# A change to a kernel

A Trainium2 kernel in raw Bass. Each change is traced through the code before it is run; then its result is given, and at the end why.

## The inputs

From the reference program:

~~~python
kernel_name = 'mk_prb_d1_jaxref_r8_77c25b'
~~~

The reference program's inputs, by name, type and shape:

~~~text
L0_attn_source: float32 [32, 256, 128]
L0_attn_Wq: float32 [16, 128, 64]
L0_attn_bq: float32 [16, 64]
L0_attn_Wk: float32 [16, 128, 64]
L0_attn_bk: float32 [16, 64]
L0_attn_Wv: float32 [16, 128, 64]
L0_attn_bv: float32 [16, 64]
L0_attn_Wc: float32 [1024, 128]
L0_attn_bc: float32 [128]
L0_ffn_gate_w: float32 [8, 128]
L0_ffn_gate_b: float32 [8]
L0_ffn_w1: float32 [8, 256, 128]
L0_ffn_b1: float32 [8, 256]
L0_ffn_w3: float32 [8, 256, 128]
L0_ffn_b3: float32 [8, 256]
L0_ffn_w2: float32 [8, 128, 128]
L0_ffn_b2: float32 [8, 128]
L0_ffn_sw1: float32 [256, 128]
L0_ffn_sb1: float32 [256]
L0_ffn_sw3: float32 [256, 128]
L0_ffn_sb3: float32 [256]
L0_ffn_sw2: float32 [128, 128]
L0_ffn_sb2: float32 [128]
~~~

## The kernel

This version passes the check below. Parts that the changes do not touch are left out, as marked.

~~~python
from contextlib import ExitStack
import numpy as np
import concourse.bass as bass
from concourse import mybir
ALU = mybir.AluOpType
ACT = mybir.ActivationFunctionType
AX = mybir.AxisListType
F32 = mybir.dt.float32
F32R = mybir.dt.float32r
I32 = mybir.dt.int32
U32 = mybir.dt.uint32
P = 128
# ... lines 13 to 21 left out
GROUP = 4
# ... lines 23 to 67 left out
def build(nc, source, Wq, bq, Wk, bk, Wv, bv, Wc, bc, gate_w, gate_b, w1, b1, w3, b3, w2, b2,
# ... lines 69 to 72 left out
    TILES = B * KT
    TOKENS = TILES * P
    GROUPS = TILES // GROUP
# ... lines 76 to 86 left out
    STATS_FIRST = 3
    STATS_PARTS = [slice(0, 2 * GROUP * STATS_FIRST), slice(2 * GROUP * STATS_FIRST, TILES)]
    SMALL, CONSTS = 7, 7
    RT_CHOSEN, RT_COUNTED, RT_STEPS = 25, 37, 52
    x_rows = source.rearrange("b l d -> (b l) d")
# ... lines 92 to 98 left out
    with ctx:
# ... lines 100 to 103 left out
        def sem(name):
            return ctx.enter_context(nc.semaphore(name))
# ... lines 106 to 109 left out
        before = sb("before", [P, P], F32R)
# ... lines 111 to 128 left out
        xs = sb("xs", [P, XS, 2 * GROUP, P])
        stats = sb("stats", [P, XS, 2 * GROUP, 6])
        moments = sb("moments", [P, TILES, 2])
        rstd = sb("rstd", [P, TILES])
        xg = sb("xg", [P, 2, GROUP, P])
        xnT = [sb(f"xnT{part}", [P, 2, GROUP * P], F32R) for part in range(2)]
# ... lines 135 to 160 left out
        qk = sb("qk", [P, 2, 2, L])
        masked_s = sb("masked_s", [P, 2, 2, SW])
        probs = sb("probs", [P, 2, 2, SW])
        neg_max = sb("neg_max", [P, 2, 2, KT])
        denom = sb("denom", [P, 2, KT, 2])
        rdenom = sb("rdenom", [P, 2, KT, 2])
        vb = sb("vb", [P, KT, 2 * P])
        vs = sb("vs", [P, 2, KT, P])
        headsT = sb("headsT", [P, 2, L])
        slot = sb("slot", [P, R_PER_SEQ, 2], I32)
        xu = sb("xu", [P, 2, P])
        xuT = [sb(f"xuT{part}", [P, 2, P], F32R) for part in range(2)]
        hb = sb("hb", [P, 4 * P])
        hgl = sb("hgl", [P, 2, 2 * P])
        gmin = sb("gmin", [P, 2, P])
        lclip = sb("lclip", [P, 2, P])
        th = sb("th", [P, 2, P])
        tg = sb("tg", [P, 2, P])
        act_a = sb("act_a", [P, 2, P])
        aT = sb("aT", [P, 2, P])
        yu = sb("yu", [P, 2, P])
        p_qk, p_v, p_s0, p_s1, p_o, p_acc, p_h, p_t = [ps(n) for n in
            ("p_qk", "p_v", "p_s0", "p_s1", "p_o", "p_acc", "p_h", "p_t")]
        p_s = [p_s0, p_s1]
        zeroed = sem("zeroed")
        zeroed_dve = sem("zeroed_dve")
        consts = sem("consts")
        bias_raw_in = sem("bias_raw_in")
        bias_hi = sem("bias_hi")
        bias_lo = sem("bias_lo")
        bias_in = sem("bias_in")
        bias_ordered = sem("bias_ordered")
        bias_in_dram = sem("bias_in_dram")
        b13_in = [sem(f"b13_in_{name}") for name in ("shared", "routed")]
        small_in = sem("small_in")
        raw_qkv_in = sem("raw_qkv_in")
        raw_13_in = [sem(f"raw_13_in{i}") for i in range(2)]
        raw_w2_in = sem("raw_w2_in")
        first_raw_in = sem("first_raw_in")
        wT_done = sem("wT_done")
        w2T_done = sem("w2T_done")
        gate_hi = sem("gate_hi")
        w2T_ready = sem("w2T_ready")
        wT_hi = sem("wT_hi")
        wT_lo = sem("wT_lo")
        qkv_hi = sem("qkv_hi")
        weights_ready = sem("weights_ready")
        sum_init = sem("sum_init")
        slots_init = sem("slots_init")
        xs_in = [sem(f"xs_in{i}") for i in range(XS)]
        stats_done = sem("stats_done")
        moments_done = sem("moments_done")
# ... lines 213 to 219 stand in the diff
        xnT_lo = sem("xnT_lo")
        xnT_stored = [sem(f"xnT_stored{i}") for i in range(2)]
        gate_done = sem("gate_done")
        logits_ready = sem("logits_ready")
        rt = sem("rt")
        gate_sub = sem("gate_sub")
        gate_exp = sem("gate_exp")
        counted = sem("counted")
        scattered = [sem(f"scattered{h}") for h in range(HALVES)]
        slots_in = [sem(f"slots_in{h}") for h in range(HALVES)]
        first_xT = sem("first_xT")
        xT_in = [sem(f"xT_in{i}") for i in range(2)]
        qk_proj = sem("qk_proj")
        qk_ready = sem("qk_ready")
        scores_done = sem("scores_done")
        masked = sem("masked")
        probs_ready = sem("probs_ready")
        rdenom_done = sem("rdenom_done")
        v_proj = sem("v_proj")
        v_biased = sem("v_biased")
        v_scaled = sem("v_scaled")
        av_done = sem("av_done")
        heads_ready = sem("heads_ready")
        wc_done = sem("wc_done")
        y_ready = sem("y_ready")
        added = sem("added")
        slot_ready = sem("slot_ready")
        xu_in = [sem(f"xu_in{i}") for i in range(2)]
        xuT_done = sem("xuT_done")
        xuT_hi = sem("xuT_hi")
        xuT_lo = sem("xuT_lo")
        h_done = sem("h_done")
        h_biased = sem("h_biased")
        hgl_done = sem("hgl_done")
        g_ready = sem("g_ready")
        l_ready = sem("l_ready")
        tanh_done = sem("tanh_done")
        tg_done = sem("tg_done")
        a_ready = sem("a_ready")
        aT_done = sem("aT_done")
        aT_ready = sem("aT_ready")
        yu_done = sem("yu_done")
        yu_ready = sem("yu_ready")
        out_stored = sem("out_stored")
        waits_apart = sem("waits_apart")
        def apart(eng):
            eng.sem_inc(waits_apart, 1)
        def unit(b, s):
            return Unit(b, s, B)
        def group_at(b, s, late):
            if not is_int(b):
                return None
            k = STEPS * b + s - late
            g = k // 2 + 1
            return g if k >= 0 and k % 2 == 0 and g < GROUPS else None
        def half_at(b, s, late):
            if not is_int(b):
                return None
            for h in range(HALVES):
                if STEPS * b + s == 2 * (GROUPS // HALVES * (h + 1) - 2) + 3 + late:
                    return h
            return None
        def w13_raw(e):
            return raw[:, 3 if e == E else 2 + e % 2, 0:4 * P].rearrange("p (w u d) -> p w u d", w=2, u=2)
        w2_raw = raw[:, 0, :].rearrange("p (e f) -> p e f", e=E)
        sw2_raw, gate_raw = raw_first[:, 0, :], raw_first[0:E, 1, :]
        def stats_at(b, s):
            k = STEPS * b + s if is_int(b) else 0
            return STATS_FIRST + k // 2 if k % 2 and k // 2 < GROUPS // 2 - STATS_FIRST else None
        w13_steps = (3, 4, 6, 11, 12, 14, 19, 20)
        def w13_at(b, s):
            return w13_steps.index(STEPS * b + s) if is_int(b) and STEPS * b + s in w13_steps else None
# ... lines 292 to 297 stand in the diff
                for par in range(2):
                    sequence(i, par)
            with eng.Fori(FIRST_R // 2 + 1, END_R // 2) as i:
                for par in range(2):
                    sequence(i, par)
            for i in range(END_R // 2, B // 2):
                for par in range(2):
# ... lines 305 to 310 stand in the diff
                sp.dma_start(raw13[w * NE + E:w * NE + NE, :], shared.rearrange("(a f) -> a f", a=1)).then_inc(bias_raw_in, 16)
            sp.dma_start(raw2[0:E, :], b2).then_inc(bias_raw_in, 16)
            sp.dma_start(raw2[E:NE, :], sb2.rearrange("(a f) -> a f", a=1)).then_inc(bias_raw_in, 16)
            for i, w in enumerate((Wq, Wk, Wv)):
                sp.dma_start(raw[:, i, :].rearrange("p (h k) -> p h k", h=H), w.rearrange("h d k -> d h k")).then_inc(raw_qkv_in, 16)
            def load_w13(e):
                for w, (routed, shared) in enumerate(((w1, sw1), (w3, sw3))):
                    src = routed[e] if e < E else shared
                    sp.dma_start(w13_raw(e)[:, w], src.rearrange("(u p) d -> p u d", p=P)).then_inc(raw_13_in[1 if e == E else e % 2], 16)
            load_w13(E)
            sp.dma_start(sw2_raw, sw2).then_inc(first_raw_in, 16)
            sp.dma_start(gate_raw, gate_w).then_inc(first_raw_in, 16)
            sp.dma_start(wc[:, :, :], Wc.rearrange("(c p) n -> p c n", p=P)).then_inc(small_in, 16)
            for j, bias in enumerate((bq, bk)):
                sp.dma_start(bqk[:, j, :], bias.rearrange("(c u) k -> (u k) c", u=2), allow_slow_non_contiguous=True).then_inc(small_in, 16)
            sp.dma_start(gate_bb[:, :], gate_b.rearrange("(a e) -> a e", a=1).to_broadcast([P, E])).then_inc(small_in, 16)
# ... lines 327 to 335 stand in the diff
                sp.dma_start(bias_dram[:, w, :], bias13[w * NE:(w + 1) * NE, :]).then_inc(bias_in_dram, 16)
            def spread_bias(e0, e1):
                src = bias_dram[e0:e1].rearrange("e w f -> (e w f)").rearrange("(a n) -> a n", a=1)
                sp.dma_start(b13[:, e0 * 4 * P:e1 * 4 * P], src.to_broadcast([P, (e1 - e0) * 4 * P])).then_inc(b13_in[e0 == 0], 16)
            sp.wait_ge(zeroed, 1)
            sp.wait_ge(bias_hi, 1)
            sp.wait_ge(bias_lo, 1)
            for part, row in enumerate((0, 32)):
                sp.dma_start(b2r[row:row + 1, :].bitcast(F32).rearrange("p (e d) -> p e d", e=NE), bias2[1 + part][:, :].bitcast(F32)).then_inc(bias_in, 16)
            sp.wait_ge(bias_in_dram, 32)
            spread_bias(E, NE)
            sp.wait_ge(zeroed_dve, 1)
# ... lines 348 to 354 stand in the diff
                for part in range(2):
                    n = GROUP // KT
                    dst = xnT_dram[g * n:(g + 1) * n].rearrange("s p (a l) -> p s a l", a=2)[:, :, part]
                    sp.dma_start(dst, xnT[part][:, g % 2].bitcast(F32).rearrange("p (s l) -> p s l", l=L)).then_inc(xnT_stored[g % 2], 16)
            def load_seq(b, par):
                sp.dma_start(xT[par][:, :, :].bitcast(F32).rearrange("p a l -> p (a l)"),
                             xnT_dram[bass.ds(b, 1)].rearrange("s p n -> (s p) n")).then_inc(xT_in[par], 16)
            def copy_out(lo, hi):
                def rows(t):
                    return t[lo:hi].rearrange("(a r) d -> a (r d)", a=P)
                sp.dma_start(rows(out_rows), rows(sum_dram)).then_inc(out_stored, 16)
            def load_slots(h):
                sp.wait_ge(scattered[h], 16 * 2 * HT)
                sp.dma_start(slots[:, h * RT:(h + 1) * RT, :].rearrange("p j c -> p (j c)"),
                             slots_dram[h].rearrange("(p j) c -> p (j c)", p=P)).then_inc(slots_in[h], 16)
            sp.wait_ge(weights_ready, 2)
            load_w13(0)
            sp.dma_start(w2_raw, w2.rearrange("e d f -> d e f")).then_inc(raw_w2_in, 16)
            sp.wait_ge(wT_done, 1)
            load_w13(1)
            store_xn(0)
            store_xnT(0)
            def init_sum(k):
                lo, hi = k * TOKENS // 4, (k + 1) * TOKENS // 4
                sp.dma_start(sum_dram[lo:hi].rearrange("(a r) d -> a (r d)", a=P), x_rows[lo:hi].rearrange("(a r) d -> a (r d)", a=P)).then_inc(sum_init, 16)
            for b in range(FIRST_R):
                for s in range(STEPS):
                    g = group_at(b, s, 0)
                    if g is not None:
                        if g + 1 < GROUPS:
                            sp.wait_ge(xnT_done, g)
                            sp.wait_ge(xn_stored[(g - 1) % 2], 16 * ((g - 1) // 2 + 1))
                            load_x(g + 1)
                        store_xn(g)
                    g = group_at(b, s, 1)
                    if g is not None:
                        store_xnT(g)
                    if STEPS * b + s in range(6, 10):
                        init_sum(STEPS * b + s - 6)
                    if STEPS * b + s == 16:
                        spread_bias(0, E)
                    e = w13_at(b, s)
                    if e is not None and e + 2 < E:
                        sp.wait_ge(wT_done, e + 2)
                        load_w13(e + 2)
                    h = half_at(b, s, SCATTERS_LATE + SCATTER_STEPS)
                    if h is not None:
                        load_slots(h)
                sp.wait_ge(v_proj, PAIRS // 2 * (b + 1))
                g = (b + 2) // (GROUP // KT)
                sp.wait_ge(xnT_stored[g % 2], 32 * (g // 2 + 1))
                load_seq(b + 2, b % 2)
            def reload(i0, i1):
                with sp.Fori(i0, i1) as i:
                    for par in range(2):
                        sp.wait_ge(v_proj, PAIRS // 2 * (2 * i + par + 1))
                        apart(sp)
                        load_seq(2 * i + par + 2, par)
            last = RT - 1
            done_in = FIRST_R + last // R_PER_SEQ
            need = max(add_index_of_tile(done_in, last % R_PER_SEQ), add_index_of_seq(HALF_SEQS - 1)) + 1
            reload(FIRST_R // 2, FIRST_R // 2 + 1)
            load_slots(HALVES - 1)
            reload(FIRST_R // 2 + 1, done_in // 2 + 1)
            sp.wait_ge(added, 16 * need)
            copy_out(0, TOKENS // HALVES)
            reload(done_in // 2 + 1, B // 2 - 1)
            sp.wait_ge(added, 16 * (add_index_of_seq(END_R - 1) + 1))
            copy_out(TOKENS // HALVES, END_R * L)
            sp.wait_ge(added, 16 * (add_index_of_seq(B - 1) + 1))
            copy_out(END_R * L, TOKENS)
            sp.wait_ge(out_stored, 48)
        @block.gpsimd
        def _(pool):
            pool.memset(b2r[:, :].bitcast(F32), 0.0).then_inc(zeroed, 1)
            pool.memset(ident[:, :], 0.0).then_inc(zeroed, 1)
            pool.memset(mask[:, :], 0.0).then_inc(zeroed, 1)
            pool.memset(before_f[:, :], 1.0).then_inc(zeroed, 1)
            pool.wait_ge(zeroed, 4)
            pool.affine_select(out=ident[:, :], in_=ident[:, :], compare_op=ALU.not_equal, fill=1.0, base=0,
                               pattern=[[-1, P]], channel_multiplier=1).then_inc(consts, 1)
            pool.affine_select(out=mask[:, 0:P], in_=mask[:, 0:P], compare_op=ALU.is_ge, fill=MASKED, base=0,
                               pattern=[[1, P]], channel_multiplier=-1).then_inc(consts, 1)
            pool.affine_select(out=before_f[:, :], in_=before_f[:, :], compare_op=ALU.is_ge, fill=0.0,
                               base=-1, pattern=[[1, P]], channel_multiplier=-1).then_inc(consts, 1)
            pool.iota(token_no[:, :], [[P, TILES]], base=0, channel_multiplier=1).then_inc(consts, 1)
            pool.iota(tile_no[:, :], [[1, RT]], base=0, channel_multiplier=0,
                      allow_small_or_imprecise_dtypes=True).then_inc(consts, 1)
            empty = slots[:, 0:RT, :]
            pool.iota(empty[:, :, 0], [[0, RT]], base=TOKENS, channel_multiplier=1).then_inc(consts, 1)
            pool.memset(empty[:, :, 1], 0).then_inc(consts, 1)
# ... lines 446 to 459 stand in the diff
                    pool.wait_ge(rt, RT_STEPS * (h + 1))
                late = max(part - first, 0)
                n0 = (part - late) * SCATTERS + late * SCATTERS // 2
                n1 = n0 + (SCATTERS // 2 if part >= first else SCATTERS)
                for n in range(n0, min(n1, 2 * HT)):
                    c, t = divmod(n, HT)
                    pool.indirect_dma_start(
                        out=slots_dram[h][:, :], out_offset=bass.IndirectOffsetOnAxis(ap=slot_row[:, h, c, t:t + 1], axis=0),
                        in_=pairs[:, h, c, t, :], in_offset=None).then_inc(scattered[h], 16)
            def gather(u):
                if is_int(u.r) and u.r in (0, RT):
                    pool.wait_ge(slots_in[u.r // RT], 16)
                if not is_int(u.r) and u.j == 0:
                    pool.wait_ge(slots_in[HALVES - 1], 16)
                if not is_int(u.r) or u.r >= R_PER_SEQ:
                    pool.wait_ge(added, 16 * (add_index_of_tile(u.b - 1, u.j) + 1))
                pool.tensor_copy(slot[:, u.j, :], slots[:, bass.ds(u.r, 1), :].rearrange("p a c -> p (a c)")).then_inc(slot_ready, 1)
                if not is_int(u.r) or u.r >= 2:
                    pool.wait_ge(xuT_done, u.r - 1)
                    apart(pool)
                pool.wait_ge(slot_ready, u.r + 1)
                apart(pool)
                pool.indirect_dma_start(out=xu[:, u.j % 2, :], out_offset=None, in_=xn_dram[:, :],
                                        in_offset=bass.IndirectOffsetOnAxis(ap=slot[:, u.j, 0:1].bitcast(U32), axis=0)).then_inc(xu_in[u.j % 2], 16)
            def before_add(n):
                if is_int(n) and n == 0:
                    pool.wait_ge(sum_init, 16 * 6)
                else:
                    pool.wait_ge(added, 16 * n)
                    apart(pool)
            def add_tile(u):
                pool.wait_ge(yu_ready, u.r + 1)
                apart(pool)
                before_add(add_index_of_tile(u.b, u.j))
                pool.indirect_dma_start(out=sum_dram[:, :], out_offset=bass.IndirectOffsetOnAxis(ap=slot[:, u.j, 0:1].bitcast(U32), axis=0),
                                        in_=yu[:, u.q, :], in_offset=None, compute_op=ALU.add).then_inc(added, 16)
            def add_seq(b, par):
                pool.wait_ge(y_ready, b + 1)
                apart(pool)
                before_add(add_index_of_seq(b))
                pool.dma_start(sum_dram[bass.ds(b * L, L)].rearrange("(t p) d -> p t d", p=P), yout[par][:, :, :],
                               accum_op=ALU.add).then_inc(added, 16)
            def sequence(i, par):
                b = 2 * i + par
# ... lines 504 to 510 stand in the diff
                    u = unit(b, s - 3)
                    if u.routed:
                        add_tile(u)
                    if s == 3 and not (is_int(b) and b == 0):
                        add_seq(b - 1, 1 - par)
                    for part in range(2 * SCATTER_STEPS):
# ... lines 517 to 523 stand in the diff
        def _(act):
            def load_stats(g):
                if g >= XS:
                    act.wait_ge(stats_done, g - XS + 1)
                act.dma_start(xs[:, g % XS], x_rows[g * 2 * GROUP * P:(g + 1) * 2 * GROUP * P].rearrange("(t p) d -> p t d", p=P)).then_inc(xs_in[g % XS], 16)
            def split_w13(e, bank):
                act.wait_ge(wT_done, 1 if e == E else e + 2)
                for w in range(2):
                    ins = act.activation(w13[0][:, (4 * e + 2 * w) * P:(4 * e + 2 * w + 2) * P].rearrange("p (two j) -> p two j", two=2),
                                         bank[:, 2 * P * w:2 * P * (w + 1)].rearrange("p (j two) -> p two j", two=2), ACT.Copy)
                ins.then_inc(wT_hi, 1)
            def halve_w2(e, n, bank, k):
                act.wait_ge(w2T_done, k)
                act.activation(w2T[:, e * P:(e + n) * P], bank[:, 0:n * P], ACT.Copy, scale=0.5).then_inc(w2T_ready, 1)
            def take_root(part):
                act.wait_ge(moments_done, part + 1)
                cols = STATS_PARTS[part]
                act.activation(rstd[:, cols], rstd[:, cols], ACT.Sqrt).then_inc(std_done, 1)
            for g in range(XS + STATS_FIRST):
                load_stats(g)
            take_root(0)
            act.wait_ge(raw_qkv_in, 48)
            for i in range(3):
                act.activation(wqkv[0][:, i, :], raw[:, i, :], ACT.Copy).then_inc(qkv_hi, 1)
            split_w13(E, p_s[0])
            halve_w2(E, 1, p_h, 1)
            act.activation(gateT[0][:, :], p_h[:, P:P + E], ACT.Copy).then_inc(gate_hi, 1)
            def split_xnT(g):
                act.wait_ge(xnT_done, g + 1)
                if g >= 2:
                    act.wait_ge(xnT_stored[g % 2], 32 * (g // 2))
                act.activation(xnT[0][:, g % 2, :], p_t[:, :], ACT.Copy).then_inc(xnT_hi, 1)
            def copy_logits(g):
                act.wait_ge(gate_done, g + 1)
                act.activation(logits[:, g * GROUP:(g + 1) * GROUP, :].rearrange("p t e -> p (t e)"), p_t[:, 0:GROUP * E],
                               ACT.Copy).then_inc(logits_ready, 1)
            def qk_evac(b, p):
                act.wait_ge(qk_proj, PAIRS * b + p + 1)
                for j in range(2):
                    ins = act.activation(qk[:, p % 2, j, :], p_qk[:, j * L:(j + 1) * L], ACT.Identity, bias=bqk[:, j, p:p + 1])
                ins.then_inc(qk_ready, 1)
            def exps(b, p, hh):
                if hh == 0 and not (is_int(b) and b == 0 and p < 2):
                    act.wait_ge(av_done, PAIRS * b + p - 1)
                act.wait_ge(masked, 2 * (PAIRS * b + p) + hh + 1)
                for kt in range(KT):
                    cols = slice(QOFF[kt], QOFF[kt] + QCOLS[kt])
                    ins = act.activation(probs[:, p % 2, hh, cols], masked_s[:, p % 2, hh, cols], ACT.Exp,
                                         bias=neg_max[:, p % 2, hh, kt:kt + 1], scale=-1.0,
                                         accum_out=denom[:, p % 2, kt, hh:hh + 1])
                ins.then_inc(probs_ready, 1)
            def heads_evac(b, p):
                act.wait_ge(av_done, PAIRS * b + p + 1)
# ... lines 577 to 614 left out
                    if s + 1 < STEPS and u.routed:
                        split_xu(u)
                    if unit(b, s - 2).routed:
                        weigh(unit(b, s - 2))
                    g = group_at(b, s, 1)
                    if g is not None:
                        split_xnT(g)
                    g = group_at(b, s, 2)
                    if g is not None:
                        copy_logits(g)
                    g = stats_at(b, s)
                    if g is not None and g + XS < GROUPS // 2:
                        load_stats(g + XS)
                    if g == GROUPS // 2 - 1:
                        take_root(1)
                    h = half_at(b, s, 2)
                    if h is not None:
                        act.wait_ge(gate_sub, h + 1)
                        act.activation(score[:, :, :], score[:, :, :], ACT.Exp).then_inc(gate_exp, 1)
            split_xnT(0)
            act.wait_ge(xnT_hi, 1)
            for par in range(2):
                act.activation(xT[par][:, 0, :], xnT[0][:, 0, par * L:(par + 1) * L].bitcast(F32), ACT.Copy).then_inc(first_xT, 1)
            act.wait_ge(small_in, 16 * SMALL)
            qk_evac(0, 0)
            copy_logits(0)
            main_loop(act, sequence)
            heads_evac(B - 1, PAIRS - 1)
        @block.tensor
        def _(pe):
            def three(dst, stat, mov, start, stop, **kw):
                pe.matmul(dst, stat[0], mov[0], start=start, stop=False, **kw)
                pe.matmul(dst, stat[1], mov[0], start=False, stop=False, **kw)
                return pe.matmul(dst, stat[0], mov[1], start=False, stop=stop, **kw)
            def turn_w13(e, bank):
                if e < E:
                    pe.wait_ge(wT_lo, e + 1)
                pe.wait_ge(raw_13_in[1 if e == E else e % 2], 32 if e == E else 32 * (e // 2 + 1 + e % 2))
                for w in range(2):
                    for u in range(2):
                        ins = pe.transpose(bank[:, (2 * w + u) * P:(2 * w + u + 1) * P], w13_raw(e)[:, w, u, :], ident[:, :])
                ins.then_inc(wT_done, 1)
            def turn_w2(k):
                pe.wait_ge(raw_w2_in, 16)
                for e in range(4):
                    ins = pe.transpose(p_h[:, e * P:(e + 1) * P], w2_raw[:, 4 * k + e, :], ident[:, :])
                ins.then_inc(w2T_done, 1)
            pe.wait_ge(consts, 3)
            turn_w13(E, p_s[0])
            pe.wait_ge(first_raw_in, 32)
            pe.transpose(p_h[:, 0:P], sw2_raw, ident[:, :])
            pe.transpose(p_h[:, P:P + E], gate_raw, ident[0:E, 0:E]).then_inc(w2T_done, 1)
            def wait_turned(b, s):
# ... lines 668 to 674 stand in the diff
                for t in range(GROUP):
                    ins = pe.transpose(p_t[:, t * P:(t + 1) * P], xg[:, g % 2, t, :], ident[:, :])
                ins.then_inc(xnT_done, 1)
            def gate(g, b, s):
                pe.wait_ge(xnT_lo, g + 1)
                wait_turned(b, s)
                for t in range(GROUP):
                    cols = slice(t * P, (t + 1) * P)
                    ins = three(p_t[:, t * E:(t + 1) * E], [xnT[k][:, g % 2, cols] for k in range(2)],
                                [gateT[k][:, :] for k in range(2)], start=True, stop=True, skip_group_check=True)
                ins.then_inc(gate_done, 1)
            def count_tokens(h, b):
                pe.wait_ge(h_biased, units_before(b + 1))
                pe.wait_ge(wT_lo, NE)
                pe.wait_ge(rt, RT_STEPS * h + RT_CHOSEN)
                m = chosen[:, :, :].rearrange("p t e -> p (t e)")
                pe.matmul(p_h[:, 0:HT * E], before[:, :], m, start=True, stop=True, skip_group_check=True)
                pe.matmul(p_h[:, HT * E:2 * HT * E], ones[:, :], m, start=True, stop=True, skip_group_check=True).then_inc(counted, 1)
            def turn_xu(u, b, s):
                pe.wait_ge(xu_in[u.j % 2], 16 * ((u.r - u.j % 2) // 2 + 1) if is_int(u.r) else 8 * (u.r - u.j % 2) + 16)
                pe.wait_ge(heads_ready, PAIRS * b + s)
                pe.transpose(p_o[:, L:L + P], xu[:, u.j % 2, :], ident[:, :]).then_inc(xuT_done, 1)
            def unit_in(u, par):
                if not (is_int(u.n) and u.n == 0):
                    pe.wait_ge(h_biased, u.n)
                if u.tt == 0 and is_int(u.b) and 0 < u.b <= 3:
                    pe.wait_ge(wT_lo, sum(k < STEPS * u.b for k in w13_steps) + 1)
                for h in range(HALVES):
                    if u.tt == 0 and is_int(u.b) and h in [half_at(u.b - 1, s, 6) for s in range(2, STEPS)]:
                        pe.wait_ge(rt, RT_STEPS * h + RT_COUNTED)
                if u.shared:
                    stat = [xT[par][:, k, u.tt * P:(u.tt + 1) * P] for k in range(2)]
                    w = [w[:, E * 4 * P:] for w in w13]
                else:
                    pe.wait_ge(xuT_lo, u.r + 1)
                    stat = [xuT[k][:, u.q, :] for k in range(2)]
                    at = bass.ds(expert[u.j] * (4 * P), 4 * P)
                    w = [w[:, at] for w in w13]
                three(p_h[:, :], stat, w, start=True, stop=True).then_inc(h_done, 1)
            def unit_turn(u, b, s):
                pe.wait_ge(a_ready, u.n + 1)
                g = group_at(b, s, 2)
                if g is not None:
                    pe.wait_ge(xnT_lo, g + 1)
                g = group_at(b, s, 3)
                if g is not None:
                    pe.wait_ge(logits_ready, g + 1)
                if unit(b, s - 3).routed:
                    pe.wait_ge(yu_ready, unit(b, s - 3).r + 1)
                pe.transpose(p_t[:, P:2 * P], act_a[:, u.q, :], ident[:, :]).then_inc(aT_done, 1)
            def unit_out(u, b, s):
                pe.wait_ge(aT_ready, u.n + 1)
# ... lines 727 to 855 left out
            pe.wait_ge(small_in, 16 * SMALL)
            main_loop(pe, sequence)
            out_projection(B - 1, PAIRS - 2)
            values(B - 1, PAIRS - 1, None)
            out_projection(B - 1, PAIRS - 1)
        @block.vector
        def _(dve):
            dve.memset(zeros[:, :], 0.0).then_inc(zeroed_dve, 1)
            dve.memset(ones2[:, :].bitcast(F32), 0.0).then_inc(zeroed_dve, 1)
            dve.wait_ge(zeroed_dve, 2)
            for row in (0, 32):
                dve.memset(ones2[row:row + 1, :].bitcast(F32), 1.0)
            dve.memset(ones[:, :].bitcast(F32), 1.0)
            for e in range(E):
                dve.memset(first_key[:, e:e + 1], float(E - e))
            dve.memset(restart[:, :, 1:], 1.0)
            dve.memset(restart[:, :, 0:1], 0.0).then_inc(weights_ready, 1)
            dve.wait_ge(bias_raw_in, 16 * 6)
            dve.tensor_copy(bias13[:, :].rearrange("p (two j) -> p two j", two=2),
                            bias13_raw[:, :].rearrange("p (j two) -> p two j", two=2)).then_inc(bias_ordered, 1)
            dve.tensor_copy(bias2[1][:, :], bias2[0][:, :]).then_inc(bias_hi, 1)
            dve.wait_ge(bias_hi, 1)
            dve.tensor_tensor(bias2[2][:, :], bias2[0][:, :], bias2[1][:, :].bitcast(F32), ALU.subtract).then_inc(bias_lo, 1)
            dve.wait_ge(consts, 3)
            dve.tensor_copy(before[:, :], before_f[:, :])
            def statistics(g):
                dve.wait_ge(xs_in[g % XS], 16 * (g // XS + 1))
                for t in range(2 * GROUP):
                    ins = dve.bn_stats(stats[:, g % XS, t, :], xs[:, g % XS, t, :])
                ins.then_inc(stats_done, 1)
                dve.wait_ge(stats_done, g + 1)
                for t in range(2 * GROUP):
                    ins = dve.bn_aggr(moments[:, 2 * GROUP * g + t, :], stats[:, g % XS, t, :])
                return ins
            def add_eps(part):
                dve.wait_ge(rstd_done, 2 * part + 1)
                cols = STATS_PARTS[part]
                dve.tensor_scalar(rstd[:, cols], moments[:, cols, 1], EPS, None, ALU.add).then_inc(moments_done, 1)
            def invert_std(part):
                dve.wait_ge(std_done, part + 1)
                cols = STATS_PARTS[part]
                dve.reciprocal(rstd[:, cols], rstd[:, cols]).then_inc(rstd_done, 1)
                dve.wait_ge(rstd_done, 2 * part + 2)
            def split_w13(e, bank):
                dve.wait_ge(wT_hi, 1 if e == E else e + 2)
                for w in range(2):
                    def halves(t):
                        return t[:, (4 * e + 2 * w) * P:(4 * e + 2 * w + 2) * P].rearrange("p (two j) -> p two j", two=2)
                    ins = dve.tensor_tensor(halves(w13[1]), bank[:, 2 * P * w:2 * P * (w + 1)].rearrange("p (j two) -> p two j", two=2),
                                            halves(w13[0]).bitcast(F32), ALU.subtract)
                ins.then_inc(wT_lo, 1)
            for g in range(STATS_FIRST):
                ins = statistics(g)
# ... lines 909 to 914 stand in the diff
            ins.then_inc(weights_ready, 1)
            def split_xnT(g):
                dve.wait_ge(xnT_hi, g + 1)
                if g >= 2:
                    dve.wait_ge(xnT_stored[g % 2], 32 * (g // 2))
                dve.tensor_tensor(xnT[1][:, g % 2, :], p_t[:, :], xnT[0][:, g % 2, :].bitcast(F32), ALU.subtract).then_inc(xnT_lo, 1)
            k = [0]
            def then(ins):
                k[0] += 1
                ins.then_inc(rt, 1)
                dve.wait_ge(rt, k[0])
            def over_experts(t):
                return t[:, :].unsqueeze(2).to_broadcast([P, HT, E])
            def subtract_max(h):
                lg = logits[:, h * HT:(h + 1) * HT, :]
                dve.wait_ge(logits_ready, GROUPS // HALVES * (h + 1))
                then(dve.tensor_reduce(red[0][:, :], lg, AX.X, ALU.max))
                dve.tensor_tensor(score[:, :, :], lg, over_experts(red[0]), ALU.subtract).then_inc(gate_sub, 1)
            def gate_softmax(h):
                dve.wait_ge(consts, CONSTS)
                dve.wait_ge(gate_exp, h + 1)
                then(dve.tensor_reduce(red[0][:, :], score[:, :, :], AX.X, ALU.add))
                then(dve.reciprocal(red[1][:, :], red[0][:, :]))
                then(dve.tensor_tensor(score[:, :, :], score[:, :, :], over_experts(red[1]), ALU.mult))
                then(dve.tensor_tensor(ranked[:, :, :], score[:, :, :], gate_bb[:, :].unsqueeze(1).to_broadcast([P, HT, E]), ALU.add))
            def choose(h, c):
                keys = first_key[:, :].unsqueeze(1).to_broadcast([P, HT, E])
                then(dve.tensor_reduce(red[0][:, :], ranked[:, :, :], AX.X, ALU.max))
                then(dve.tensor_tensor(scratch[:, :, :], ranked[:, :, :], over_experts(red[0]), ALU.is_equal))
                then(dve.tensor_tensor(scratch[:, :, :], scratch[:, :, :], keys, ALU.mult))
                then(dve.tensor_reduce(red[0][:, :], scratch[:, :, :], AX.X, ALU.max))
                then(dve.tensor_tensor(hit[c][:, :, :], keys, over_experts(red[0]), ALU.is_equal))
                if c == 0:
                    then(dve.scalar_tensor_tensor(out=ranked[:, :, :], in0=hit[0][:, :, :], scalar=MASKED, in1=ranked[:, :, :],
                                                  op0=ALU.mult, op1=ALU.add))
                then(dve.tensor_tensor(scratch[:, :, :], hit[c][:, :, :], score[:, :, :], ALU.mult))
                then(dve.tensor_reduce(weight[c][:, :], scratch[:, :, :], AX.X, ALU.add))
                then(dve.tensor_copy(pairs[:, h, c, :, 1].bitcast(F32), weight[c][:, :]))
                then(dve.tensor_copy(pairs[:, h, c, :, 0], token_no[:, h * HT:(h + 1) * HT]))
            def choose_first(h):
                choose(h, 0)
            def choose_second(h):
                choose(h, 1)
                then(dve.tensor_tensor(chosen[:, :, :], hit[0][:, :, :], hit[1][:, :, :], ALU.add))
                assert k[0] == RT_STEPS * h + RT_CHOSEN, k[0]
            def place(h):
                dve.wait_ge(counted, h + 1)
                then(dve.tensor_copy(count[:, :, :], p_h[:, HT * E:2 * HT * E].rearrange("p (t e) -> p e t", e=E)))
                then(dve.tensor_tensor_scan(upto[:, :, :].rearrange("p e t -> p (e t)"), restart[:, :, :].rearrange("p e t -> p (e t)"),
                                            count[:, :, :].rearrange("p e t -> p (e t)"), 0.0, ALU.mult, ALU.add))
                then(dve.tensor_scalar(per_e_i[:, :], upto[:, :, HT - 1], float(P - 1), None, ALU.add))
                then(dve.tensor_single_scalar(per_e_i[:, :], per_e_i[:, :], 7, ALU.arith_shift_right))
                then(dve.tensor_copy(per_e[0][:, :], per_e_i[:, :]))
                then(dve.memset(per_e[1][:, :], 1.0))
                then(dve.tensor_tensor_scan(per_e[2][:, :], per_e[1][:, :], per_e[0][:, :], 0.0, ALU.mult, ALU.add))
                then(dve.tensor_tensor(per_e[3][:, :], per_e[2][:, :], per_e[0][:, :], ALU.subtract))
                then(dve.tensor_scalar(per_e[3][:, :], per_e[3][:, :], float(P), None, ALU.mult))
                then(dve.tensor_tensor(upto[:, :, :], upto[:, :, :], count[:, :, :], ALU.subtract))
# ... lines 973 to 976 left out
            def place_choice(h, c):
                then(dve.tensor_tensor(scratch[:, :, :], hit[c][:, :, :], ranked[:, :, :], ALU.mult))
# ... lines 979 to 982 left out
                then(dve.scalar_tensor_tensor(out=slot_row[:, h, c, :], in0=slot_i[1][:, :], scalar=float(RT), in1=slot_i[2][:, :],
                                              op0=ALU.mult, op1=ALU.add))
# ... lines 985 to 1016 left out
            def scale_values(b, p):
# ... lines 1018 to 1021 left out
                dve.tensor_tensor(vs[:, p % 2].rearrange("p t (h k) -> p t h k", h=2),
                                  vb[:, :, :].rearrange("p t (h k) -> p t h k", h=4)[:, :, 2 * (p % 2):2 * (p % 2) + 2, :],
                                  rdenom[:, p % 2].unsqueeze(3).to_broadcast([P, KT, 2, DK]), ALU.mult).then_inc(v_scaled, 1)
            def split_xu(u):
                dve.wait_ge(xuT_hi, u.r + 1)
                dve.tensor_tensor(xuT[1][:, u.q, :], p_o[:, L:L + P], xuT[0][:, u.q, :].bitcast(F32), ALU.subtract).then_inc(xuT_lo, 1)
            def unit_product(u, expert):
# ... lines 1029 to 1034 left out
                dve.tensor_tensor(hgl[:, u.q, :], hb[:, 2 * P:4 * P], hb[:, 0:2 * P], ALU.mult).then_inc(hgl_done, 1)
# ... lines 1036 to 1039 left out
            def unit_gate(u):
                dve.wait_ge(tanh_done, u.n + 1)
                dve.scalar_tensor_tensor(out=tg[:, u.q, :], in0=th[:, u.q, :], scalar=1.0, in1=gmin[:, u.q, :],
                                         op0=ALU.add, op1=ALU.mult).then_inc(tg_done, 1)
            def unit_linear(u):
# ... lines 1045 to 1047 left out
                dve.scalar_tensor_tensor(out=act_a[:, u.q, :], in0=lclip[:, u.q, :], scalar=1.0, in1=tg[:, u.q, :],
                                         op0=ALU.add, op1=ALU.mult).then_inc(a_ready, 1)
# ... lines 1050 to 1055 left out
            def sequence(i, par):
                b = 2 * i + par
                for s in range(STEPS):
# ... lines 1059 to 1064 left out
                    if g is not None:
                        ins = statistics(g)
                        if g == GROUPS // 2 - 1:
                            ins.then_inc(rstd_done, 1)
# ... lines 1069 to 1106 left out
            dve.tensor_tensor(gateT[1][:, :], p_h[:, P:P + E], gateT[0][:, :].bitcast(F32), ALU.subtract).then_inc(weights_ready, 1)
# ... lines 1108 to 1125 left out
~~~

## The check

Each version is built for the chip and then run in the instruction-level simulator with its race detector on. The run must end, and the outputs must be finite and agree with the reference within bounds. A version can fail by a data race, a semaphore race, a deadlock, NaN or inf, wrong values, a read of memory that it has not written, or a refusal by the build. The simulator fills memory that was never written with NaN and refuses most reads of bytes that still belong to an earlier tile.

## Change 1, to the kernel above

~~~diff
--- before.py
+++ after.py
@@ -213,7 +213,7 @@
         std_done = sem("std_done")
         rstd_done = sem("rstd_done")
         xg_in = [sem(f"xg_in{i}") for i in range(2)]
-        xn_done = sem("xn_done")
+        xn_done = [sem(f"xn_done_{name}") for name in ("first", "later")]
         xn_stored = [sem(f"xn_stored{i}") for i in range(2)]
         xnT_done = sem("xnT_done")
         xnT_hi = sem("xnT_hi")
@@ -292,6 +292,14 @@
         def w2_at(b, s):
             return b if is_int(b) and b < E // 4 and s == 2 else None
         weight_of_slot = slot[:, :, 1:2].bitcast(F32)
+        def normalise(eng, g):
+            eng.wait_ge(rstd_done, 2 if g < 2 * STATS_FIRST else 4)
+            eng.wait_ge(xg_in[g % 2], 16 * (g // 2 + 1))
+            for t in range(GROUP):
+                n = g * GROUP + t
+                ins = eng.tensor_scalar(xg[:, g % 2, t, :], xg[:, g % 2, t, :], moments[:, n, 0:1], rstd[:, n:n + 1],
+                                        ALU.subtract, ALU.mult)
+            ins.then_inc(xn_done[g > 0], 1)
         block = ctx.enter_context(nc.Block())
         def main_loop(eng, sequence):
             for i in range(FIRST_R // 2 + 1):
@@ -305,6 +313,9 @@
                     sequence(i, par)
         @block.sync
         def _(sp):
+            def load_x(g):
+                sp.dma_start(xg[:, g % 2], x_rows[g * GROUP * P:(g + 1) * GROUP * P].rearrange("(t p) d -> p t d", p=P)).then_inc(xg_in[g % 2], 16)
+            load_x(0)
             raw13, raw2 = bias13_raw, bias2[0]
             for w, (routed, shared) in enumerate(((b1, sb1), (b3, sb3))):
                 sp.dma_start(raw13[w * NE:w * NE + E, :], routed).then_inc(bias_raw_in, 16)
@@ -327,9 +338,6 @@
             for k, bias in enumerate((bc, sb2)):
                 sp.dma_start(out_bias[:, k, :], bias.rearrange("(a e) -> a e", a=1).to_broadcast([P, P])).then_inc(small_in, 16)
             sp.dma_start(bv_bb[:, :], bv.rearrange("h k -> (h k)").rearrange("(a n) -> a n", a=1).to_broadcast([P, H * DK])).then_inc(small_in, 16)
-            def load_x(g):
-                sp.dma_start(xg[:, g % 2], x_rows[g * GROUP * P:(g + 1) * GROUP * P].rearrange("(t p) d -> p t d", p=P)).then_inc(xg_in[g % 2], 16)
-            load_x(0)
             load_x(1)
             sp.wait_ge(bias_ordered, 1)
             for w in range(2):
@@ -348,7 +356,7 @@
             sp.dma_start(xn_dram[TOKENS:TOKENS + P, :], zeros[:, :]).then_inc(sum_init, 16)
             sp.dma_start(sum_dram[TOKENS:TOKENS + P, :], zeros[:, :]).then_inc(sum_init, 16)
             def store_xn(g):
-                sp.wait_ge(xn_done, g + 1)
+                sp.wait_ge(xn_done[g > 0], max(g, 1))
                 sp.dma_start(xn_dram[g * GROUP * P:(g + 1) * GROUP * P].rearrange("(t p) d -> p t d", p=P), xg[:, g % 2]).then_inc(xn_stored[g % 2], 16)
             def store_xnT(g):
                 sp.wait_ge(xnT_lo, g + 1)
@@ -446,14 +454,6 @@
             pool.wait_ge(consts, CONSTS)
             for h in range(HALVES):
                 pool.dma_start(slots_dram[h].rearrange("(p j) c -> p (j c)", p=P), empty.rearrange("p j c -> p (j c)")).then_inc(slots_init, 16)
-            def normalise(g):
-                pool.wait_ge(rstd_done, 2 if g < 2 * STATS_FIRST else 4)
-                pool.wait_ge(xg_in[g % 2], 16 * (g // 2 + 1))
-                for t in range(GROUP):
-                    n = g * GROUP + t
-                    ins = pool.tensor_scalar(xg[:, g % 2, t, :], xg[:, g % 2, t, :], moments[:, n, 0:1], rstd[:, n:n + 1],
-                                             ALU.subtract, ALU.mult)
-                ins.then_inc(xn_done, 1)
             def scatter_slots(h, part, first):
                 if part == 0:
                     pool.wait_ge(slots_init, 16 * HALVES)
@@ -504,7 +504,7 @@
                 for s in range(STEPS):
                     g = group_at(b, s, 0)
                     if g is not None:
-                        normalise(g)
+                        normalise(pool, g)
                     nxt = unit(b, s + 2)
                     if s + 2 < STEPS and nxt.routed:
                         gather(nxt)
@@ -517,7 +517,6 @@
                         h = half_at(b, s, SCATTERS_LATE + part)
                         if h is not None:
                             scatter_slots(h, part, STEPS * (FIRST_R - b) - s + part)
-            normalise(0)
             main_loop(pool, sequence)
             add_seq(B - 1, 1)
         @block.scalar
@@ -668,7 +667,7 @@
                 if STEPS * b + s >= 1:
                     pe.wait_ge(aT_ready, units_before(b) + min(s, 2))
             def turn_xn(g, b, s):
-                pe.wait_ge(xn_done, g + 1)
+                pe.wait_ge(xn_done[g > 0], max(g, 1))
                 if g >= 1:
                     pe.wait_ge(logits_ready, g)
                 wait_turned(b, s)
@@ -909,6 +908,7 @@
             ins.then_inc(rstd_done, 1)
             add_eps(0)
             invert_std(0)
+            normalise(dve, 0)
             for i in range(3):
                 dve.wait_ge(qkv_hi, i + 1)
                 ins = dve.tensor_tensor(wqkv[1][:, i, :], raw[:, i, :], wqkv[0][:, i, :].bitcast(F32), ALU.subtract)
~~~

### Trace

1. The hunks, in order.
 - `xn_done` becomes a list of two semaphores, `xn_done_first` and `xn_done_later`.
 - `normalise(eng, g)` is defined before the block. It touches `xg`, `moments`, `rstd`, and `xn_done[g > 0]`.
 - In the sync block, `load_x` and `load_x(0)` move to the front of the queue, and `load_x(1)` stays in place.
 - `store_xn(g)` waits on `xn_done[g > 0]` for `max(g, 1)`.
 - The Pool-local `normalise` is removed.
 - Pool's sequence calls `normalise(pool, g)`, and Pool's `normalise(0)` before `main_loop` is removed.
 - `turn_xn` on PE waits as `store_xn` does.
 - Vector gains `normalise(dve, 0)` after `invert_std(0)`.

2. Names. `normalise` uses `rstd_done`, `xg_in`, `moments`, `rstd`, `xg` and `xn_done`. All of them are created above its definition, and `GROUP`, `ALU`, and `STATS_FIRST` exist too. `load_x` is defined at the top of `_(sp)`, and its later uses `load_x(1)` and `load_x(g + 1)` are in the same function. The printed uses of `xn_done` are all converted. The diff touches no use in the omitted lines.

3. Counts of `xn_done`.
 - g = 0: `normalise(dve, 0)` increments index 0 once, and both waiters ask for `max(0, 1)` = 1.
 - g = 1: Pool increments index 1 to 1, and the waiters ask for 1.
 - g = 2: value 2, wait 2. A middle group g = 7 gives value 7, wait 7. The last, g = GROUPS - 1, gives GROUPS - 1 increments and a wait of GROUPS - 1.
 `group_at` returns `k // 2 + 1`, so it starts at 1 when k = 0 and Pool never repeats group 0. Each semaphore has increments from one engine only, so Pool's finish of group 1 cannot satisfy a wait meant for group 0. With one shared semaphore that would have been possible; the split closes it.

4. Does Vector read `rstd` and `moments` safely? The last `bn_aggr` of the first three statistics groups carries `ins.then_inc(rstd_done, 1)`, giving 1. `add_eps(0)` waits for 1, writes `rstd[:, 0:24]` and increments `moments_done`. Scalar's `take_root(0)` waits for that and increments `std_done`. `invert_std(0)` waits for `std_done`, and its reciprocal raises `rstd_done` to 2, followed by `dve.wait_ge(rstd_done, 2 * part + 2)`, which is 2. The Trainium skill (VectorE: DVE Perf Modes) warns that a `[P,1]` scalar operand written by the preceding Vector instruction is read stale without a semaphore. Here both that wait and the one inside `normalise` (2, since 0 < 6) stand between. Tiles 0 to 3 lie inside the 24 finished columns, and their `bn_aggr` writes precede the one that raised 1.

5. Does Vector read `xg[:, 0]` before it has landed? `eng.wait_ge(xg_in[0], 16)` waits for the full count of `load_x(0)`. Could a second load add partial counts to that wait? `load_x(2)` is the next user of `xg_in[0]`. It is issued on sync only at g = 1, after `sp.wait_ge(xnT_done, 1)` and `sp.wait_ge(xn_stored[0], 16)`. Both follow `xn_done[0]` = 1, which follows Vector's wait. The full 16 can only come from the first load.

6. Overwrite of slot 0. `load_x(2)` must follow Vector's four writes, PE's four transposes and the store of group 0. The transposes come under `xnT_done` ≥ 1, the store under `xn_stored[0]` ≥ 16. Vector's last `tensor_scalar` carries the increment that both consumers wait on, and strict FIFO on Vector covers the first three. Nothing is left unordered there.

7. Waits lost from Pool with `normalise(0)`: `rstd_done` ≥ 2 and `xg_in[0]` ≥ 16. Pool's first call is now g = 1 at b = 0, s = 0. It waits itself for `rstd_done` ≥ 2 and `xg_in[1]` ≥ 16 (16 * (0 + 1)). At g = 2 it waits `xg_in[0]` ≥ 32, which only arrives after `load_x(2)`, so after Vector's writes of slot 0. At g = 6 it waits `rstd_done` ≥ 4, as before. Nothing printed before the first group relied on the removed pair: the slot initialisation waits on `consts`, gathers on `slots_in`.

8. Pool on group 1 and Vector on group 0 may overlap in time. They write `xg[:, 1]` and `xg[:, 0]`, disjoint bytes, and both only read `moments` and `rstd`. Vector's later writes of `rstd` are columns 24 onward and those of `moments` are tiles 24 onward, while Pool's groups 1 to 5 read tiles 4 to 23. These too are disjoint. Port sharing only delays one engine.

9. Legality on Vector. `tensor_scalar` takes fp32 input and output in SBUF and two `[P,1]` pointer scalars, which must share a dtype. `moments` and `rstd` are created with the same default form and `xg` likewise. Output and input are the identical pattern, so a 2-port mode writes each element only at the place it is read; the overlap hazard in that skill page concerns partial overlap with a shift. All operands start at partition 0, so no quadrant mismatch arises.

10. Can Vector's new waits close a cycle? Vector now blocks on `xg_in[0]` before the QKV splits. That load is the first instruction on sync and has no wait ahead of it. `rstd_done` is already met. Upstream, Scalar's `take_root(0)` stands before `raw_qkv_in`, and `load_stats` for g ≥ XS needs only `stats_done` from Vector's earlier work. PE is not needed by anything before `normalise(dve, 0)`. Sync waits for `weights_ready` ≥ 2 before `store_xn(0)`, which Vector reaches after the splits; these need `qkv_hi` from Scalar, fed by sync DMAs that are issued without waiting on that path. No cycle.

11. Moving `load_x(0)` earlier. It passes no wait, since every instruction it overtakes on sync is a plain DMA issue. Its target slot has no earlier user in the printed lines. `bias_raw_in`, `small_in` and `first_raw_in` counts do not change. The allocations of `bias13_raw` and `bias2` are left out, but the old order also had no wait between those loads and `load_x(0)`.

12. One semaphore is added; the printed list plus the rest is far below 256. Values of group 0 come from the same fp32 subtract and multiply.

13. Weighing. No fault follows from the printed lines. The riskiest new access is Vector's in-place normalisation of `xg[:, 0]` with freshly made `rstd`. It is closed by `dve.wait_ge(rstd_done, 2 * part + 2)` and `eng.wait_ge(xg_in[g % 2], 16 * (g // 2 + 1))`, and downstream by the separate `xn_done[0]`. The forecast is that the version should pass.

Verdict before the run: it passes the check (chance of passing: 95 in 100).

### Result

The version passed the check.

## Why change 1 passed

A near version failed with a semaphore race:

~~~text
SemaphoreRace: Pool (I-373) increments semaphore 136:xn_done from 1 to 2 and is not ordered after PE (I-3501)'s wait for it >= 1, which can be met by DVE (I-8018) (incremented it to 1) and also by this update: on hardware the wait may pass after either.
~~~

From that version to this one:

~~~diff
--- before.py
+++ after.py
@@ -214,5 +214,5 @@
         rstd_done = sem("rstd_done")
         xg_in = [sem(f"xg_in{i}") for i in range(2)]
-        xn_done = sem("xn_done")
+        xn_done = [sem(f"xn_done_{name}") for name in ("first", "later")]
         xn_stored = [sem(f"xn_stored{i}") for i in range(2)]
         xnT_done = sem("xnT_done")
@@ -300,5 +300,5 @@
                 ins = eng.tensor_scalar(xg[:, g % 2, t, :], xg[:, g % 2, t, :], moments[:, n, 0:1], rstd[:, n:n + 1],
                                         ALU.subtract, ALU.mult)
-            ins.then_inc(xn_done, 1)
+            ins.then_inc(xn_done[g > 0], 1)
         block = ctx.enter_context(nc.Block())
         def main_loop(eng, sequence):
@@ -357,5 +357,5 @@
             sp.dma_start(sum_dram[TOKENS:TOKENS + P, :], zeros[:, :]).then_inc(sum_init, 16)
             def store_xn(g):
-                sp.wait_ge(xn_done, g + 1)
+                sp.wait_ge(xn_done[g > 0], max(g, 1))
                 sp.dma_start(xn_dram[g * GROUP * P:(g + 1) * GROUP * P].rearrange("(t p) d -> p t d", p=P), xg[:, g % 2]).then_inc(xn_stored[g % 2], 16)
             def store_xnT(g):
@@ -668,5 +668,5 @@
                     pe.wait_ge(aT_ready, units_before(b) + min(s, 2))
             def turn_xn(g, b, s):
-                pe.wait_ge(xn_done, g + 1)
+                pe.wait_ge(xn_done[g > 0], max(g, 1))
                 if g >= 1:
                     pe.wait_ge(logits_ready, g)
~~~

The easiest place to break is the producer count. Group 0 is now normalised on Vector by `normalise(dve, 0)`, and group 1 on Pool. Pool's call waits only for `rstd_done` ≥ 2 and `xg_in[1]` ≥ 16, and neither says that Vector has finished group 0.

In the near version both engines raised one `xn_done`. PE's wait for group 0 was `g + 1` = 1, which either engine's increment could meet. The message says this: Pool (I-373) raises it from 1 to 2, unordered after PE (I-3501)'s wait for ≥ 1, which DVE (I-8018) was meant to meet. On a chip Pool could come first, and PE could transpose `xg[:, 0]` before it is normalised (not run). `store_xn(0)` had the same wait, but sync reaches it only after `weights_ready` ≥ 2, which Vector raises behind `normalise(dve, 0)`; the message does not name it.

The line `ins.then_inc(xn_done[g > 0], 1)` gives each engine its own semaphore. Both consumers use `max(g, 1)`: 1 on the first semaphore for group 0, then 1, 2, … on the second, where Pool alone increments in order. In the kernel before the change Pool did every group, so the single count was in order.

The rule comes from the message: an increment that can meet a wait meant for another must be ordered after that wait or after the increments that the wait counted.

The trace in hindsight. The forecast was right. Step 3 decided it: it recounted both semaphores, found one incrementing engine for each, and said that a shared one would let Pool's group 1 satisfy the wait meant for group 0, which is the near version's failure. Steps 4 to 8 hold on recount: `rstd_done` 2, `xg_in[0]` 16 then 32, tiles 4 to 23 against 24 onward. Step 11 touched left-out allocations but rested on the order of the printed sync instructions. Step 12 gave no full semaphore count; the build's acceptance settles it.

To carry over. When one trip of a counted producer loop moves to another engine, check whether each wait on the shared count can be met by either engine's increment, and whether every consumer's count is rewritten for the semaphores after a split.
